# Final-layer attention preparation: when the scratch buffers of `prepare()` are taken and when the index broadcasts are loaded, relative to the hot-node products

A Trainium2 kernel in Tile, reviewed for correctness before it was run.

## The reference

~~~python
import numpy as np
import jax
import jax.numpy as jnp
def _softmax(x, axis=-1):
    return jax.nn.softmax(x, axis=axis)
def _gelu(x):
    return jax.nn.gelu(x, approximate=True)
def _silu(x):
    return jax.nn.silu(x)
def _sigmoid(x):
    return jax.nn.sigmoid(x)
def _layernorm(x, axis=-1, eps=1e-05):
    m = jnp.mean(x, axis=axis, keepdims=True)
    v = jnp.var(x, axis=axis, keepdims=True)
    return (x - m) / jnp.sqrt(v + eps)
def _scatter_add(tgt, idx, src, axis=0):
    return tgt.at[idx].add(src)
def _segment_sum(src, seg, n):
    return jax.ops.segment_sum(src, seg, n)
kernel_name = 'mk_gnn_resnorm_d2_gnn_r16_d9120f'
def setup_inputs(seed: int=0):
    np.random.seed(seed)
    _w = jnp.asarray
    def _rec_inputs():
        import jax
        import jax.numpy as jnp
        _gk = jax.random.key(seed)
        x = -0.0003713 + 1 * jax.random.normal(jax.random.fold_in(_gk, 1), (6250, 256), jnp.float32)
        src = jax.random.randint(jax.random.fold_in(_gk, 2), (100000,), 0, 6250, jnp.int32)
        dst = jnp.minimum((6250 * jax.random.uniform(jax.random.fold_in(_gk, 3), (100000,)) ** 2.0).astype(jnp.int32), 99999)
        _o = jnp.argsort(dst, stable=True)
        src = src[_o]
        dst = dst[_o]
        edge_type_8 = jax.random.randint(jax.random.fold_in(_gk, 12), (100000,), 0, 8, jnp.int32)
        return (x, src, dst, edge_type_8)
    x, src, dst, edge_type_8 = _rec_inputs()
    def _L0_gnn_setup():
        import jax, jax.numpy as jnp
        import numpy as np
        N, E, D, R, L = (3125, 15625, 256, 8, 3)
        key = jax.random.key(seed)
        k = jax.random.split(key, 7)
        scale = 1.0 / np.sqrt(D)
        x = jax.random.normal(k[0], (N, D), dtype=jnp.float32)
        edge_index = jax.random.randint(k[1], (2, E), 0, N, dtype=jnp.int64)
        edge_type = jax.random.randint(k[2], (E,), 0, R, dtype=jnp.int64)
        W_rel = jax.random.normal(k[3], (L, R, D, D), dtype=jnp.float32) * scale
        W_root = jax.random.normal(k[4], (L, D, D), dtype=jnp.float32) * scale
        bias = jax.random.normal(k[5], (L, D), dtype=jnp.float32) * 0.02
        return {'x': x, 'edge_index': edge_index, 'edge_type': edge_type, 'W_rel': W_rel, 'W_root': W_root, 'bias': bias}
    _L0_gnn_all = _L0_gnn_setup()
    _L0_gnn_in = {k: v for k, v in _L0_gnn_all.items() if k in ('W_rel', 'W_root', 'bias')}
    del _L0_gnn_all
    def _L1_gnn_setup():
        import jax, jax.numpy as jnp
        import numpy as np
        N, IN_CH, HEADS, OUT_CH, E = (3125, 256, 4, 64, 50000)
        key = jax.random.key(seed)
        k1, k2, k3, k4, k5 = jax.random.split(key, 5)
        x = jax.random.normal(k1, (N, IN_CH), dtype=jnp.float32)
        edge_index = jax.random.randint(k2, (2, E), 0, N, dtype=jnp.int64)
        bw = float(np.sqrt(6.0 / (IN_CH + HEADS * OUT_CH)))
        ba = float(np.sqrt(6.0 / (HEADS + OUT_CH)))
        weight = jax.random.uniform(k3, (IN_CH, HEADS * OUT_CH), jnp.float32, -bw, bw)
        attn_l = jax.random.uniform(k4, (HEADS, OUT_CH), jnp.float32, -ba, ba)
        attn_r = jax.random.uniform(k5, (HEADS, OUT_CH), jnp.float32, -ba, ba)
        return {'x': x, 'edge_index': edge_index, 'weight': weight, 'attn_l': attn_l, 'attn_r': attn_r}
    _L1_gnn_all = _L1_gnn_setup()
    _L1_gnn_in = {k: v for k, v in _L1_gnn_all.items() if k in ('weight', 'attn_l', 'attn_r')}
    del _L1_gnn_all
    return {'x': x, 'src': src, 'dst': dst, 'edge_type_8': edge_type_8, 'L0_gnn_W_rel': _L0_gnn_in['W_rel'], 'L0_gnn_W_root': _L0_gnn_in['W_root'], 'L0_gnn_bias': _L0_gnn_in['bias'], 'L1_gnn_weight': _L1_gnn_in['weight'], 'L1_gnn_attn_l': _L1_gnn_in['attn_l'], 'L1_gnn_attn_r': _L1_gnn_in['attn_r']}
def reference(x, src, dst, edge_type_8, L0_gnn_W_rel, L0_gnn_W_root, L0_gnn_bias, L1_gnn_weight, L1_gnn_attn_l, L1_gnn_attn_r):
    import jax
    import jax.numpy as jnp
    def _L0_gnn_ref(x, edge_index, edge_type, W_rel, W_root, bias):
        import jax, jax.numpy as jnp
        import numpy as np
        N, E, D, R, L = (3125, 15625, 256, 8, 3)
        src, dst = (edge_index[0], edge_index[1])
        n_layers = W_rel.shape[0]
        for l in range(n_layers):
            xr = jnp.einsum('nd,rde->rne', x, W_rel[l])
            msg = xr[edge_type, src]
            agg = jax.ops.segment_sum(msg, dst, num_segments=x.shape[0])
            x = jax.nn.relu(agg + x @ W_root[l] + bias[l])
        return x
    def _L1_gnn_ref(x, edge_index, weight, attn_l, attn_r):
        import jax, jax.numpy as jnp
        import numpy as np
        N, IN_CH, HEADS, OUT_CH, E = (3125, 256, 4, 64, 50000)
        heads, out_ch = attn_l.shape
        n = x.shape[0]
        xt = jnp.matmul(x, weight).reshape(-1, heads, out_ch)
        row, col = (edge_index[0], edge_index[1])
        alpha_l = jnp.einsum('ehd,hd->eh', xt[row], attn_l)
        alpha_r = jnp.einsum('ehd,hd->eh', xt[col], attn_r)
        alpha = jax.nn.softmax(jax.nn.leaky_relu(alpha_l + alpha_r, 0.01), axis=1)
        tmp = jnp.einsum('nh,nhd->nd', alpha[:n], xt[col[:n]])
        out = jnp.broadcast_to(tmp[:, None, :], (n, heads, out_ch))
        return out.reshape(n, heads * out_ch)
    edge_index = jnp.stack([src, dst])
    x = _layernorm(x + _L0_gnn_ref(x, edge_index, edge_type_8, L0_gnn_W_rel, L0_gnn_W_root, L0_gnn_bias), axis=-1)
    x = _layernorm(x + _L1_gnn_ref(x, edge_index, L1_gnn_weight, L1_gnn_attn_l, L1_gnn_attn_r), axis=-1)
    return x
~~~

## The kernel before

This version deadlocked:

~~~text
DeadlockException: Deadlock detected!
Tile msg_37878 (needed by I-37881, InstDMACopy from kernel.py::508) is waiting for a slot of tag 'msg' (without tag= or offset=, a tile's tag is its name) of pool 'mp' (bufs=7); all of that tag's slots are held by msg_37309, msg_37391, msg_37461, msg_37532, msg_37627, msg_37690, msg_37771.
Tile u0_36943 (needed by I-36944, InstDMACopy from kernel.py::1118) is waiting for a slot of tag 'u0' (without tag= or offset=, a tile's tag is its name) of pool 'hp' (bufs=1); all of that tag's slots are held by u0_36941.
If the tiles on a line above must be live at the same time, raise bufs= for their tag or give some of them another tag.
  line 1748, in kernel: with tile.TileContext(nc) as tc:
~~~

Parts that the change does not touch are left out, as marked.

~~~python
import math
from contextlib import ExitStack
from itertools import chain
import concourse.bass as bass
import concourse.tile as tile
from concourse import bass_isa, mybir
from concourse.bass import ds
from concourse.masks import make_identity
from concourse._compat import with_exitstack
F32 = mybir.dt.float32
I32 = mybir.dt.int32
BF16 = mybir.dt.bfloat16
F32R = mybir.dt.float32r
U8 = mybir.dt.uint8
F16 = mybir.dt.float16
AF = mybir.ActivationFunctionType
ALU = mybir.AluOpType
AX = mybir.AxisListType
PSUM = bass.MemoryType.PSUM
SP = mybir.EngineType.SP
DRAM = bass.MemoryType.DRAM
DVE = mybir.EngineType.DVE
P = 128
EPS = 1e-5
GT = 4
NS = (4, 3)
PAD = 32
MARGIN = 800
CHUNK = 64
HOTS = (128, 192, 192)
FIRST = 32
SELS = 6
LOWS = 3
NEAR = 450
DB = 32
PREP_AT, MARK_AT, PICK_AT, OPEN = 140, 144, 150, 7
PIECE = 6
WB = 32
STEP, SLACK, HOT_US, DENSE_US, TURN_US = 5.0, 3.0, 1.9, 0.432, 0.45
AHEAD = 4
ALL, BOTH, HEAD, HEAVY, MID, END = (0, 1, 2), (1, 2), (0,), (0, 3), (1,), (2,)
LEAD = 10
CALM = 8
BEFORE = 6
GWIN = 256
GK = 8
GCW = 512
class Plan:
# ... lines 49 to 95 left out
    def rows_of(self, n):
        m = self.E * (math.sqrt((n + 1) / self.N) - math.sqrt(n / self.N))
        return math.ceil((m + 5.5 * math.sqrt(m)) / P)
    def high(self, t):
        return max(self.N * ((P * (t + 1) + MARGIN) / self.E) ** 2, 127.0)
    def low(self, t):
        low = self.N * (max(0.0, P * t - MARGIN) / self.E) ** 2 - 1.0
        return max(low, self.base + 1.0) if t >= self.TH else low
# ... lines 104 to 122 left out
):
    nc = tc.nc
    N, D = x.shape
    E = src.shape[0]
    L, R = w_rel.shape[0], w_rel.shape[1]
    H, DH = attn_l.shape
    KC = D // P
    pl = Plan(N, E, R)
    NT, T, CH, WMAX = pl.NT, pl.T, pl.CH, pl.WMAX
    LAST = N - (NT - 1) * P
    assert R * WMAX * KC <= 512 and E >= NT * P and NT <= P and NT % GT <= 1
    const = ctx.enter_context(tc.tile_pool(name="const", bufs=1))
    dram = ctx.enter_context(tc.tile_pool(name="dram", bufs=1, space=DRAM))
    xs = [x] + [dram.tile([N, D], F32, name=f"x{l}") for l in range(1, L)]
    xb = [dram.tile([N, 3 * D], BF16, name="xb0")] + [dram.tile([N + 1, 3 * D], BF16, name=f"xb{l}") for l in range(1, L)]
    flag = const.tile([1, 1], I32, name="flag")
# ... lines 139 to 143 left out
def fast(tc, const, pl, x, xs, xb, src, dst, edge_type, w_rel, w_root, bias, weight,
         attn_l, attn_r, out, flag):
    nc = tc.nc
    N, D = x.shape
    E = src.shape[0]
    L, R = w_rel.shape[0], w_rel.shape[1]
    H, DH = attn_l.shape
    KC = D // P
    NT, T, CH, WMAX = pl.NT, pl.T, pl.CH, pl.WMAX
    KR = KC * R
    with ExitStack() as top:
        tab = top.enter_context(tc.tile_pool(name="tab", bufs=1))
        ident = tab.tile([P, P], F32, name="ident")
        idx = tab.tile([P, CH * P], I32, name="idx")
        key = tab.tile([P, CH * P], BF16, name="key")
        pos = tab.tile([1, CH * P], I32, name="pos")
        iota_p = tab.tile([P, 1], F32, name="iota_p")
        eps = tab.tile([P, 1], F32, name="eps")
        bias_b = tab.tile([P, L, D], F32, name="bias_b")
        w1x = tab.tile([P, KC, D + 2 * H], F32, name="w1x")
        altab = tab.tile([P, NT, H], F32, name="altab")
        al3 = tab.tile([P, 3, NT, H], BF16, name="al3")
        ga = tab.tile([P, NT, H], F32, name="ga")
        hif = tab.tile([P, NT], F32, name="hif")
        dt = tab.tile([P, NT], F32, name="dt")
        yT0 = tab.tile([P, KC, P], F32, name="yT0")
        A = tab.tile([P, NT, CHUNK * R], U8, name="A")
        psi = top.enter_context(tc.tile_pool(name="psi", bufs=1, space=PSUM))
        iota = psi.tile([P, max(R * WMAX, NT * R)], F32, name="iota")
        hd = tab.tile([P, pl.TC], F32, name="hd")
        key1 = tab.tile([P, pl.K1 - pl.THS[-1]], BF16, name="key1")
        first = [t for _, g in pl.order(pl.THS[-1])[:BEFORE] for t in g]
        away = {t: n for n, t in enumerate(sorted(first))}
        idx1 = tab.tile([P, len(away)], I32, name="idx1")
        rel1 = tab.tile([P, len(away)], F32, name="rel1")
        iota16 = tab.tile([P, NT * R], F16, name="iota16")
        dram = top.enter_context(tc.tile_pool(name="lanes", bufs=1, space=DRAM))
        lane = dram.tile([NT * P], I32, name="lane")
        edges = dram.tile([2 * P * P], I32, name="edges")
        cnts = [dram.tile([P, NT * CHUNK * R], U8, name=f"cnts{c}")
                for c in range(max(HOTS) // CHUNK)]
        with tc.tile_pool(name="ps_p", bufs=2, space=PSUM) as ps_p:
            tables(tc, pl, ps_p, src, dst, edge_type, ident, idx, key, pos, iota, iota_p,
                   lane, edges, hd, key1, iota16, hif, dt, flag, R, H)
        y = dram.tile([NT * P, D], F32, name="y")
        hp = top.enter_context(tc.tile_pool(name="hp", bufs=1))
        with ExitStack() as s:
            wp = s.enter_context(tc.tile_pool(name="wp", bufs=1))
            sp = s.enter_context(tc.tile_pool(name="sp", bufs=1))
            xp = s.enter_context(tc.tile_pool(name="xp", bufs=3))
            ps_w = s.enter_context(tc.tile_pool(name="ps_w", bufs=6, space=PSUM))
            ps_d = s.enter_context(tc.tile_pool(name="ps_d", bufs=1, space=PSUM))
            mp = s.enter_context(tc.tile_pool(name="mp", bufs=7))
            op = s.enter_context(tc.tile_pool(name="op", bufs=AHEAD + 2))
            S = [sp.tile([P, KR, n * P + PAD], F32, name=f"S{f}") for f, n in enumerate(NS)]
            keep = {}
            hold = {j: sp.tile([P, D], F32, name=f"hold{j}") for j in sorted(pl.shared(pl.TM))}
# ... lines 201 to 205 left out
            def load_w(l):
                q = nc.sync if l else nc.scalar
                wr = wp.tile([P, KC, R, D], F32, name="wr")
                wo = wp.tile([P, KC, D], F32, name="wo")
# ... lines 210 to 234 left out
def tables(tc, pl, ps_t, src, dst, edge_type, ident, idx, key, pos, iota, iota_p, lane, edges, hd,
           key1, iota16, hif, dt, flag, R, H):
    nc = tc.nc
    E, NT, T, CH, WMAX = pl.E, pl.NT, pl.T, pl.CH, pl.WMAX
    TF = E // P
    with tc.tile_pool(name="prep", bufs=1) as prep:
        make_identity(nc, ident)
        row = prep.tile([P, iota.shape[1]], F32, name="row")
# ... lines 243 to 246 left out
        tn = prep.tile([P, CH], F32, name="tn")
# ... lines 248 to 252 left out
        for i, (a, eng) in enumerate(((src, nc.sync), (dst, nc.scalar), (edge_type, nc.sync))):
            r = prep.tile([P, CH, P], I32, name=f"raw{i}")
# ... lines 255 to 267 left out
            flt.append(prep.tile([P, CH, P], F32, name=f"flt{i}"))
# ... lines 269 to 272 left out
        def turned(o, f, c0, c1):
            pt = ps_t.tile([P, 4 * P], F32, name="pt")
# ... lines 275 to 280 left out
        wm = prep.tile([P, CH], F32, name="wm")
# ... lines 282 to 284 left out
        wn = prep.tile([P, CH], F32, name="wn")
        nc.vector.tensor_scalar(wn, wm, 1.0, None, op0=ALU.add)
        lim = float(pl.N) / float(E) ** 2
        most = prep.tile([P, CH], F32, name="most")
# ... lines 289 to 292 left out
        least = prep.tile([P, CH], F32, name="least")
# ... lines 294 to 298 left out
        lo = prep.tile([P, CH], F32, name="lo")
        lo2 = prep.tile([P, CH], F32, name="lo2")
        base = prep.tile([P, CH], F32, name="base")
        nc.vector.tensor_scalar(base, tn, float(pl.TH) - 0.5, float(pl.base), op0=ALU.is_gt, op1=ALU.mult)
        hi = prep.tile([P, CH], F32, name="hi")
        posf = prep.tile([P, CH], F32, name="posf")
        qt = prep.tile([P, CH], F32, name="qt")
        at = prep.tile([P, CH], F32, name="at")
# ... lines 307 to 312 left out
        def place(o, c0, c1):
# ... lines 314 to 318 left out
            if m0 < m1 and c0 <= m0 < c1:
                up = prep.tile([P, 1], F32, name="up")
                m = prep.tile([P, 1], F32, name="m")
# ... lines 322 to 326 left out
        for c0, c1 in parts:
# ... lines 328 to 341 left out
            pr = ps_t.tile([P, 4 * P], F32, name="pt")
# ... lines 343 to 346 left out
        ph = ps_t.tile([P, 4 * P], F32, name="pt")
# ... lines 348 to 351 left out
        masked = prep.tile([P, 64], F32, name="masked")
# ... lines 353 to 360 left out
        hn_i = prep.tile([P, NT], I32, name="hn_i")
        nc.vector.tensor_scalar(hn_i, idx[:, :NT], 7, None, op0=ALU.arith_shift_right)
        nc.vector.tensor_copy(hif, hn_i)
        hi_i = prep.tile([P, 2, P], I32, name="hi_i")
        pk = prep.tile([P, 2, P], F32, name="pk")
        pl_f = prep.tile([P, 2, P], F32, name="pl_f")
        tail = prep.tile([P, 2, P], F32, name="tail")
        lane_f = prep.tile([P, 2, P], F32, name="lane_f")
# ... lines 369 to 392 left out
        lane_i = prep.tile([P, P], I32, name="lane_i")
# ... lines 394 to 396 left out
        a = prep.tile([P, CH], F32, name="a")
        b = prep.tile([P, CH], F32, name="b")
        bad = prep.tile([P, CH], F32, name="bad")
# ... lines 400 to 426 left out
        tot = prep.tile([P, 1], F32, name="tot")
        one = prep.tile([P, P], F32, name="one")
        nc.vector.memset(one, 1.0)
        nc.vector.tensor_reduce(tot, bad, AX.X, ALU.add)
        pf = ps_t.tile([P, 4 * P], F32, name="pt")
        nc.tensor.matmul(pf[:, 0:1], one, tot, start=True, stop=True)
        nc.vector.tensor_copy(flag, pf[0:1, 0:1])
def fold_weights(tc, mp, w1x, weight, attn_l, attn_r):
    nc = tc.nc
    D = weight.shape[0]
    H, DH = attn_l.shape
    KC = D // P
    nc.sync.dma_start(w1x[:, :, :D], weight.rearrange("(k p) e -> p k e", p=P))
    for i, a in enumerate((attn_r, attn_l)):
        t = mp.tile([P, GT, 3 * D], BF16, name="msg").rearrange("p q d -> p (q d)").bitcast(
# ... lines 442 to 449 left out
def layer(tc, pl, l, final, groups, ready, S, hold, A, hd, key1, edges, cnts, flag, idx, key, pos, iota,
          iota16, ident, load_w, bias_b, x, xs, xb, eps, w1x, altab, y, att, apart, keep, mp, op, xp, hp, ps_w, ps_d, H):
    nc = tc.nc
    N, D = x.shape
    KC = D // P
    R = S[0].shape[1] // KC
    NT = pl.NT
    LAST = N - (NT - 1) * P
    NG = len(groups)
    table = xs[l]
    TH, HOT = pl.THS[l], HOTS[l]
# ... lines 461 to 472 left out
    def onehot(i, groups=groups, TH=TH, HOT=HOT, ahead=False):
        g = groups[i][1]
        w = R * pl.W[g[0] // WB]
        if ahead or split(i):
            oh = op.tile([P, GT, R * pl.WMAX], BF16, name="oh")
# ... lines 478 to 493 left out
    def gather(i):
        g = groups[i][1]
        msg = mp.tile([P, GT, 3 * D], BF16, name="msg")
# ... lines 497 to 511 left out
    def rearranged(ts):
        for a in range(0, len(ts), 64):
            n = min(len(ts), a + 64) - a
            o = idx[:, ts[a]:ts[a] + n]
            t = xp.tile([P, 2 * P], F32, name="moved", tag="xin", bufs=3)
# ... lines 517 to 523 left out
    def sources(i, groups=groups):
        g = groups[i][1]
        so = xp.tile([P, KC, P], F32, name="so", tag="xT", bufs=4).rearrange(
# ... lines 527 to 532 left out
    def matrices(i, so, oh, groups=groups):
# ... lines 534 to 536 left out
        for q in range(0, len(g), 2):
            pb = ps_w.tile([P, 512], F32, name="pw")
# ... lines 539 to 542 left out
            m = xp.tile([P, D], F32, name="m", tag="xres", bufs=2).bitcast(BF16)
# ... lines 544 to 546 left out
    def windows(i, msg, oh):
# ... lines 548 to 553 left out
        for n, (q, t) in enumerate(reversed(list(enumerate(g)))):
            if n % nb == 0:
                pb = ps_w.tile([P, 512], F32, name="pw")
# ... lines 557 to 570 left out
    def add(i, wins, vals):
        f, g = groups[i]
        n = NS[f]
        W = pl.W[g[0] // WB]
# ... lines 575 to 587 left out
    def load_rows(j):
        n = rows(j)
        t = xp.tile([P, D], F32, name="xin", bufs=3)
# ... lines 591 to 595 left out
    def load_residual(j):
        n = rows(j)
        t = xres[j] = xp.tile([P, D], F32, name="xres", tag="xres", bufs=2)
# ... lines 599 to 601 left out
    def turn(t, xT=None):
        pt = ps_w.tile([P, 512], F32, name="pw")
        for k in range(KC):
            nc.tensor.transpose(pt[:, k * P:(k + 1) * P], t[:, k * P:(k + 1) * P], ident)
        if xT is None:
            xT = xp.tile([P, KC, P], F32, name="xT", bufs=4)
# ... lines 608 to 618 left out
    def dense(f, j, xT):
        pd = ps_d.tile([P, 512], F32, name="pd")
# ... lines 621 to 646 left out
    def finish(f, j, pd):
# ... lines 648 to 653 left out
        if not final:
            hb = xp.tile([P, 3, D], BF16, name="hb", tag="yt", bufs=2)
            h = xp.tile([P, D], F32, name="h", bufs=2)
            rest = xp.tile([P, D], F32, name="hr", tag="xres", bufs=2)
# ... lines 658 to 672 left out
        z = xp.tile([P, D], F32, name="h", bufs=2)
        nc.vector.tensor_tensor(z, pd[:, :D], bias_b[:, l], ALU.add)
        nc.vector.scalar_tensor_tensor(z, z, 0.0, xres.pop(j), op0=ALU.max, op1=ALU.add)
        st = xp.tile([P, 6], F32, name="st")
        mv = xp.tile([P, 2], F32, name="mv")
        rs = xp.tile([P, 1], F32, name="rs")
# ... lines 679 to 683 left out
        yt = xp.tile([P, D], F32, name="yt", tag="yt", bufs=2)
# ... lines 685 to 687 left out
    def logits(j, yt):
# ... lines 689 to 695 left out
        pt = ps_w.tile([P, 512], F32, name="pw")
# ... lines 697 to 701 left out
        if j == 0:
            keep["vd"] = xp.tile([P, H], F32, name="vd", bufs=1)
# ... lines 704 to 712 left out
    def thirds(o, v):
        n = v.shape[0]
        r = xp.tile([P, H], F32, name="third", bufs=1)
# ... lines 716 to 719 left out
    def buffer(k, dtype, cols):
        return hp.tile([P, cols], dtype, name=f"u{k}", tag=f"u{k}")
    def build():
        B = 2
# ... lines 724 to 755 left out
    def lists():
        M = CHUNK + 1
        CUT = 20
        room = hp.tile([P, 4096], BF16, name="u3", tag="u3")
# ... lines 760 to 767 left out
        one = hp.tile([P, 1], BF16, name="one")
        wrong = hp.tile([1, 2], F32, name="wrong")
        more = hp.tile([P, P], I32, name="more")
# ... lines 771 to 778 left out
        for chunk in chunks:
            LO, HI = pl.bands[chunk]
            for t0 in range(LO, HI, CUT):
# ... lines 782 to 788 left out
                pc = ps_w.tile([P, 512], F32, name="pw")
# ... lines 790 to 824 left out
        fl = [hp.tile([P, len(ts)], F32, name=f"fl{i}") for i in range(3)]
# ... lines 826 to 857 left out
    def count(chunk, pace=BOTH):
# ... lines 859 to 861 left out
        G = 1 if chunk else 2
# ... lines 863 to 868 left out
        pt = ps_w.tile([P, 512], F32, name="pw")
# ... lines 870 to 881 left out
        LOW = 4
        pairs = [(n, i) for n in nodes for i in range(rows_[n])]
        lows, made = {}, []
        work = hp.tile([P, 4096], BF16, name="u2", tag="u2")
        most = hp.tile([P, max(1, len(many))], F32, name="most")
# ... lines 887 to 893 left out
        for m in range(len(pairs) + SELS - 2):
            if m < len(pairs):
                n, i = pairs[m]
                q = place[n, i]
                if (q // LOW) not in lows:
                    lows[q // LOW] = low_of(len(lows))
                    b = q // LOW * LOW
                    nc.vector.tensor_tensor(
                        lows[q // LOW], iota[:, :P].unsqueeze(1).to_broadcast([P, LOW, P]),
                        lanes[:, b:b + LOW].unsqueeze(2).to_broadcast([P, LOW, P]), ALU.is_equal)
                oh = sel_of(m)
                nc.vector.tensor_scalar(oh, iota16, float(512 * n), keys[:, q:q + 1],
                                        op0=ALU.add, op1=ALU.is_equal)
                made.append((n, i, lows[q // LOW][:, q % LOW], oh))
            if m >= SELS - 2:
                n, i, low, oh = made.pop(0)
                if i == 0:
                    pc = ps_w.tile([P, 512], F32, name="pw")
                nc.tensor.matmul(pc[:, :NT * R], low, oh, start=(i == 0), stop=(i == rows_[n] - 1))
                if i == rows_[n] - 1:
                    c = n - nodes[0]
# ... lines 915 to 919 left out
            turns += 1
            if turns >= 2 and (m < SELS - 2 or i == rows_[n] - 1):
                turns = 0
                yield pace
# ... lines 924 to 926 left out
        over = hp.tile([P, 2], F32, name="over")
        nc.vector.tensor_reduce(over[:, 0:1], most, AX.X, ALU.max)
        nc.vector.tensor_scalar(over[:, 1:2], over[:, 0:1], 255.5, None, op0=ALU.is_gt)
        ones = hp.tile([P, 1], F32, name="ones")
        nc.vector.memset(ones, 1.0)
        pc = ps_w.tile([P, 512], F32, name="pw")
# ... lines 933 to 935 left out
    def products(l):
        B = GT
        C = CHUNK * R
        assert C == 512
        cs = range(HOTS[l] // CHUNK)
        table = xs[l]
        loads = [range(a, min(a + B, NT)) for a in range(0, NT, B)][::-1]
        units = [(m, c) for m in range(len(loads)) for c in cs]
        room = A.rearrange("p j s -> p (j s)")
        sums = [room[:, c * 4 * KC * C:(c + 1) * 4 * KC * C].bitcast(F32).rearrange(
# ... lines 946 to 949 left out
        def load_counts(m):
            js = loads[m]
            for c in cs:
                nc.sync.dma_start(kept[m % 2][:, c * B * C:c * B * C + len(js) * C],
                                  cnts[c][:, js[0] * C:(js[-1] + 1) * C])
        def stored(m):
            return keep["layer"] == l or keep["stored"][l - 1].issuperset(loads[m])
        def load(m):
            js = loads[m]
            assert stored(m)
            keep["loaded"] = tick[0]
            t = ts[m] = mp.tile([P, GT, 3 * D], BF16, name="msg").rearrange(
                "p q d -> p (q d)").bitcast(F32)[:, :B * D].rearrange("p (q d) -> p q d", d=D)
            full = len(js) if js[-1] < NT - 1 or LAST == P else len(js) - 1
            if full < len(js):
                nc.vector.memset(t[:, full], 0.0)
                nc.sync.dma_start(t[:LAST, full], table[(js[0] + full) * P:N, :])
            if full:
                assert full in (1, GT)
                nc.sync.dma_start(t[:, :full], table[js[0] * P:(js[0] + full) * P, :].rearrange(
                    "(p t) d -> p t d", p=P))
        def split_rows(m):
            g = len(loads[m])
            t = ts.pop(m)
            keep["loaded"] = None
            top, rest = tops[m] = buffer(0, F32R, B * D), buffer(1, F32R, B * D)
            nc.scalar.copy(top[:, :g * D], t[:, :g].rearrange("p t d -> p (t d)"))
            return lambda: nc.vector.tensor_tensor(rest[:, :g * D], t[:, :g].rearrange("p t d -> p (t d)"),
                                    top[:, :g * D], ALU.subtract)
        def cast(n):
            m, c = units[n]
            g = len(loads[m])
            cn = cns[n] = buffer(2 + n % 2, F32R, B * C)
            nc.scalar.copy(cn[:, :g * C], kept[m % 2][:, c * B * C:c * B * C + g * C])
        def multiply(n, k):
            m, c = units[n]
            ph = ps_w.tile([P, 512], F32, name="pw")
            g = len(loads[m])
            for part in tops[m]:
                for i in range(g):
                    nc.tensor.matmul(
                        ph[:, :C], part[:, i * D + k * P:i * D + (k + 1) * P],
                        cns[n][:, i * C:(i + 1) * C], start=(i == 0 and part is tops[m][0]),
                        stop=(i == g - 1 and part is tops[m][1]))
            left[l] -= 1
            return ph
        def add_up(n, k, ph):
# ... lines 997 to 1002 left out
        load_counts(0)
        while not stored(0):
            yield HEAD
        load(0)
# ... lines 1007 to 1010 left out
        for n, (m, c) in enumerate(units):
            more = m + 1 < len(loads)
            yield HEAVY
            ph = multiply(n, 0)
            yield MID
            if c == 0 and more:
                load_counts(m + 1)
            if n + 1 < len(units):
# ... lines 1019 to 1023 left out
            yield MID
            if c == len(cs) - 2 and more:
                while not stored(m + 1):
                    yield HEAD
                load(m + 1)
            less = split_rows(m + 1) if c == len(cs) - 1 and more else None
            if less and keep["late"]():
                less = less()
# ... lines 1032 to 1035 left out
            if c == len(cs) - 1 and keep["layer"] == l and not keep["late"]():
                yield HEAD
        while not {3, 4} <= set(keep["cleared"][l]):
            yield HEAD
        for c in cs:
# ... lines 1041 to 1046 left out
        yield HEAD
    al3, ga, hif, yT0, lane, dst, iota_p, dt = att
    pending, opn = [], []
    def destinations():
        DH, W = D // H, KC * P
        vd3, xt, s2, work, ohd = keep["more"]
        low, high = halves(A)
        while "vd" not in keep:
            yield
            yield
        yp = work[:, :H * (W + DB)]
        nc.vector.memset(yp, 0.0)
        for k in range(KC):
            nc.scalar.copy(
                yp.rearrange("p (h q) -> p h q", q=W + DB)[:, :, k * P:k * P + DB],
                yT0[:, k, :DB].unsqueeze(1).to_broadcast([P, H, DB]))
        thirds(vd3, keep["vd"])
        yield
        yield
        pz = ps_w.tile([P, 512], F32, name="pw")
# ... lines 1067 to 1071 left out
        yield
        nc.scalar.copy(xt, pz[:, :DH])
        yield
        half = (NT + 1) // 2
        for t0 in (0, half):
            while keep.get("high", 0) < min(t0 + half, NT):
                yield
                yield
            pb = ps_w.tile([P, 512], F32, name="pw")
            g = min(half, NT - t0)
            for u in range(g):
                nc.tensor.matmul(pb[:, u * 3 * H:(u + 1) * 3 * H], high[:, (t0 + u) * P:(t0 + u + 1) * P],
                                 vd3.rearrange("p c h -> p (c h)"), start=True, stop=True)
            yield
            nc.vector.tensor_reduce(
                s2[:, t0:t0 + g], pb[:, :g * 3 * H].rearrange("p (t c h) -> p t h c", c=3, h=H),
                AX.X, ALU.add)
            if t0 == 0:
                yield
        keep["s2"] = s2
        yield
        nc.vector.tensor_tensor(ohd, iota[:, :DB].unsqueeze(1).to_broadcast([P, NT, DB]),
                                dt.unsqueeze(2).to_broadcast([P, NT, DB]), ALU.is_equal)
        keep["ohd"] = True
    def prepare():
        low, high = halves(A)
        DH = D // H
        room, work = buffer(2, F32, 2048), buffer(3, F32, 2048)
        at = [0]
        def piece(n, dtype=F32):
# ... lines 1102 to 1105 left out
        v3 = piece(OPEN * 3 * H // 2, BF16).rearrange("p (n c h) -> p n c h", n=OPEN, c=3)
        vd3 = piece(3 * H // 2, BF16).rearrange("p (c h) -> p c h", c=3)
        xt, s2 = piece(DH), piece(NT * H).rearrange("p (t h) -> p t h", h=H)
        ohd = piece(NT * DB // 2, BF16).rearrange("p (t d) -> p t d", d=DB)
        keep["att"] = mask, v3, xt, ohd
        keep["more"] = vd3, xt, s2, work, ohd
        B = 4
        parts = [range(a, min(a + B, NT)) for a in range(0, NT, B)]
        wide = [range(a, min(a + 2 * B, NT)) for a in range(0, NT, 2 * B)]
        def numbers(js, a):
            t = buffer(0, I32, GT * D)
            n = len(js) * P
            nc.sync.dma_start(t[:, :n], a[js[0] * P:js[0] * P + n].partition_broadcast(P))
            return js[0] * P, n, t
        def marks(o, first, n, t):
            for c in range(0, n, 512):
                g = min(512, n - c)
                nc.vector.tensor_scalar(o[:, first + c:first + c + g], t[:, c:c + g], iota_p, None,
                                        op0=ALU.is_equal)
        loads = [(js, a) for a in (lane, dst) for js in wide]
        ints = [numbers(*loads.pop(0)) for _ in range(3)]
        while any(left) or step[0] < MARK_AT:
            yield
        def mark(o):
            marks(o, *ints.pop(0))
            if loads:
                ints.append(numbers(*loads.pop(0)))
        for _ in wide:
            mark(low)
            yield
            yield
        while step[0] < PICK_AT:
            yield
        assert summed and not pending
        split3(nc, xp, al3.rearrange("p c j h -> p c (j h)"), altab.rearrange("p j h -> p (j h)"))
        for m, js in enumerate(parts):
            if m % 2 == 1 or m == len(parts) - 1:
                mark(high)
                keep["high"] = js[-1] + 1
            t = buffer(1, F32, GT * D)
            hot = t[:, :len(js) * NT].rearrange("p (a b) -> p a b", b=NT)
            nc.vector.tensor_tensor(
                hot, iota[:, :NT].unsqueeze(1).to_broadcast([P, len(js), NT]),
                hif[:, js[0]:js[-1] + 1].unsqueeze(2).to_broadcast([P, len(js), NT]),
                ALU.is_equal)
            todo = []
            for j0 in range(js[0], js[-1] + 1, 2):
                n = min(2, js[-1] + 1 - j0)
                pb = ps_w.tile([P, 512], F32, name="pw")
                for u in range(n):
                    for c in range(3):
                        nc.tensor.matmul(
                            pb[:, u * NT * H:(u + 1) * NT * H],
                            low[:, (j0 + u) * P:(j0 + u + 1) * P],
                            al3[:, c].rearrange("p j h -> p (j h)"),
                            start=(c == 0), stop=(c == 2))
# ... lines 1162 to 1171 left out
            yield
        while "ohd" not in keep:
            yield
        nc.vector.tensor_tensor(ga, ga, keep["s2"], ALU.add)
        yield
    last = {}
    for (f, j), i in ready.items():
        if f == 0 or j not in late:
            last[j] = (i, f)
    fetch = {}
# ... lines 1182 to 1186 left out
    held, turned, xTs = {}, [], {}
    ohs, sos, mats = keep.pop("next", None) or ([], {}, {})
    ohs += [onehot(i) for i in range(len(ohs), min(AHEAD, NG))]
    fin, log = [], []
    def jobs():
        yield from build()
        built.append(True)
        while tick[0] < FIRST:
            yield HEAD
        for m in range(len(xs)):
            for c in range(HOTS[m - 1] // CHUNK if m else 0, HOTS[m] // CHUNK):
                yield from count(c)
            yield from products(m)
        while True:
            yield ()
    def light():
        waits = keep.get("loaded")
        return (spent[0] < STEP * step[0] + SLACK or late_hot()
                or waits is not None and tick[0] - waits >= 3)
    def late_hot():
        return left[l] * 1.2 > last_step - step[0]
    def work(place, free=False):
        if step[0] >= NG - CALM and not final or partial(step[0]):
            return
        if place in want[0] and (want[0] != HEAVY or free or light()):
            n = sum(left)
            want[0] = next(job)
            if sum(left) < n:
                spent[0] += HOT_US
    def length(i):
        g = groups[i][1]
        w = R * pl.W[g[0] // WB] / 2400
        return len(g) * KC * (3 * max(0.026, w) * (1 + partial(i)) if split(i) else 4 * w)
    want, step, spent = keep["want"], [0], [12.0 if l else 0.0]
    keep["layer"], keep["late"] = l, late_hot
    last_step = ready[1, 0] - 6 - 4 * (l == 0)
# ... lines 1223 to 1235 left out
    for i in range(NG + 5):
        ahead = final and i >= PREP_AT
        if ahead:
            next(prep, None)
        step[0] = i
        tick[0] += 1
        if l or i >= 4:
            next(keep["side"], None)
        spent[0] = max(spent[0], STEP * i)
        if l == 0 and keep.get("apart") or l == 1 and i > 1:
            for k in range(2):
                a = (pl.TM, pl.THS[-1])[k]
                if l == 0:
                    a = max(a, min(t for f, g in groups[:i] for t in g if f == k))
                b = keep["moved"][k]
                if b - a >= 64 or l and b > a:
                    keep["moved"][k] = max(a, b - 64)
                    rearranged(list(range(keep["moved"][k], b)))
                    break
        work(0)
        for j in sorted(fetch.get(i, []), reverse=True):
            held[j] = load_rows(j)
# ... lines 1258 to 1264 left out
        if i == NG - 2 and not final:
            o, so, m = keep["next"]
            m[0] = matrices(0, so.pop(0), o[0], pl.order(pl.THS[l + 1]))
        for f, j, pd in fin:
            closing.append(finish(f, j, pd))
# ... lines 1270 to 1321 left out
def layernorm(nc, pool, o, z, n, eps, tag):
    st = pool.tile([P, n, 6], F32, name=f"st_{tag}")
    mv = pool.tile([P, n, 2], F32, name=f"mv_{tag}")
    rs = pool.tile([P, n], F32, name=f"rs_{tag}")
# ... lines 1326 to 1333 left out
def store(nc, out, o, j0, g):
    N = out.shape[0]
    NT = (N + P - 1) // P
# ... lines 1337 to 1343 left out
def softmax(nc, a, s, m, g, H):
# ... lines 1345 to 1350 left out
    nc.vector.tensor_tensor(a, a, m.unsqueeze(2).to_broadcast([P, g, H]), ALU.mult)
def halves(A):
    v = A.rearrange("p j s -> p (j s)").bitcast(BF16)
    n = v.shape[1] // 2
    return v[:, n:], v[:, :n]
def split3(nc, pool, o, v):
    r = pool.tile(list(v.shape), F32, name="rest", bufs=1)
# ... lines 1358 to 1362 left out
def attention(tc, pl, opn, A, ga, att, ident, eps, y, out, H):
    nc = tc.nc
    NT = pl.NT
    D = y.shape[1]
    DH = D // H
    NL = len(opn)
# ... lines 1369 to 1372 left out
    G = 7
# ... lines 1374 to 1376 left out
    with ExitStack() as s:
        q1 = s.enter_context(tc.tile_pool(name="q1", bufs=1))
        q2 = s.enter_context(tc.tile_pool(name="q2", bufs=2))
        q3 = s.enter_context(tc.tile_pool(name="q3", bufs=len(parts)))
        ps_2 = s.enter_context(tc.tile_pool(name="ps_2", bufs=5, space=PSUM))
        ps_3 = s.enter_context(tc.tile_pool(name="ps_3", bufs=2, space=PSUM))
        ygs = []
        for js in parts:
            t = q3.tile([P, G, D], F32, name="yg")
# ... lines 1386 to 1388 left out
        sc = q1.tile([P, NT, H], F32, name="sc")
        C = NL * 3 * H
        U = 512 // C
        for t0 in range(0, NT, U):
            g = min(U, NT - t0)
            pg = ps_2.tile([P, 512], F32, name="p2")
# ... lines 1395 to 1398 left out
            sel = q2.tile([P, U, NL, 3 * H], F32, name="sel")
# ... lines 1400 to 1406 left out
        a = q1.tile([P, NT, H], F32, name="a")
        m = q1.tile([P, NT], F32, name="m")
        softmax(nc, a, sc, m, NT, H)
        bn = q1.tile([P, NT, H, DB], F32, name="bn")
# ... lines 1411 to 1415 left out
        def weighted(c):
            js = parts[c]
            g = len(js)
            bt = q2.tile([P, G, P], F32, name="bt")
            for u0 in range(0, g, 4):
                n = min(4, g - u0)
                pb = ps_2.tile([P, 512], F32, name="p2")
# ... lines 1423 to 1426 left out
            po = pos[c] = ps_3.tile([P, 512], F32, name="p3")
# ... lines 1428 to 1436 left out
        def measured(js, z):
            g = len(js)
            st = q2.tile([P, G, 6], F32, name="st")
            mv = q2.tile([P, G, 2], F32, name="mv")
# ... lines 1441 to 1445 left out
        def rooted(js, mv):
            rs = q2.tile([P, G], F32, name="rs")
            nc.scalar.activation(rs[:, :len(js)], mv[:, :len(js), 1], AF.Sqrt, bias=eps)
            return rs
        def scaled(js, mv, rs):
            g = len(js)
            nb = q2.tile([P, G], F32, name="nb")
# ... lines 1453 to 1456 left out
        def normed(js, z, rs, nb):
            g = len(js)
            o = q2.tile([P, G, D], F32, name="o")
# ... lines 1460 to 1480 left out
def general(tc, x, src, dst, edge_type, w_rel, w_root, bias, weight, attn_l, attn_r, out):
    nc = tc.nc
    N, D = x.shape
    E = src.shape[0]
    L, R = w_rel.shape[0], w_rel.shape[1]
    H, DH = attn_l.shape
    KC = D // P
    NT = (N + P - 1) // P
    NP = NT * P
    EB = P * GK
    NB = (E + EB - 1) // EB
    NFB = E // EB
    TP = (E - NFB * EB) // GK
    assert TP * GK == E - NFB * EB
    LAST = N - (NT - 1) * P
    AW = NP + GWIN
    TW = D + H
    CW = GCW
    with ExitStack() as ctx:
        const = ctx.enter_context(tc.tile_pool(name="gconst", bufs=1))
        dram = ctx.enter_context(tc.tile_pool(name="gdram", bufs=1, space=DRAM))
        ident = const.tile([P, P], F32, name="gident")
        make_identity(nc, ident)
        iota = const.tile([P, GWIN], F32, name="giota")
        nc.gpsimd.iota(iota, pattern=[[1, GWIN]], base=0, channel_multiplier=0,
                       allow_small_or_imprecise_dtypes=True)
        eps = const.tile([P, 1], F32, name="geps")
        nc.vector.memset(eps, EPS)
        bias_sb = const.tile([P, L, KC], F32, name="gbias")
        with nc.allow_non_contiguous_dma("768 biases"):
            nc.scalar.dma_start(bias_sb, bias.rearrange("l (k p) -> p l k", p=P))
        xr = dram.tile([N * R, D], F32, name="xr")
        tab = dram.tile([N, TW], F32, name="gtab")
        tab_l = dram.tile([N, H], F32, name="gtab_l")
        agg_pool = ctx.enter_context(tc.tile_pool(name="aggp", bufs=1))
        agg = agg_pool.tile([P, KC, AW], F32, name="agg")
# ... lines 1517 to 1526 left out
        with ExitStack() as s:
            idxp = s.enter_context(tc.tile_pool(name="gidxp", bufs=1))
            wp = s.enter_context(tc.tile_pool(name="gw", bufs=1))
            p2 = s.enter_context(tc.tile_pool(name="gp2", bufs=2))
            ps_t = s.enter_context(tc.tile_pool(name="gps_t", bufs=2, space=PSUM))
            ps_m = s.enter_context(tc.tile_pool(name="gps_m", bufs=3, space=PSUM))
            ps_w = s.enter_context(tc.tile_pool(name="gps_w", bufs=2, space=PSUM))
            idx = idxp.tile([P, NB, GK], I32, name="gidx_t")
            rel = idxp.tile([P, NB, GK], F32, name="grel")
            lo_i = idxp.tile([P, NB], I32, name="glo_i")
            more_i = idxp.tile([P, NB], I32, name="gmore_i")
# ... lines 1538 to 1544 left out
            with tc.tile_pool(name="gprep", bufs=1) as prep:
                ty = prep.tile([P, NB, GK], I32, name="gty")
                dsti = prep.tile([P, NB, GK], I32, name="gdsti")
# ... lines 1548 to 1553 left out
                mm = prep.tile([P, 2, NB], F32, name="gmm")
                mx = prep.tile([P, 2, NB], F32, name="gmx")
                tmp = prep.tile([P, NB, GK], F32, name="gtmp")
# ... lines 1557 to 1574 left out
            def dense(l, wr, wo):
                for c in range((NP + CW - 1) // CW):
# ... lines 1577 to 1579 left out
                    xT = p2.tile([P, KC, CW], F32, name="gxT")
                    if l == 0:
                        xin = p2.tile([P, CW // P, D], F32, name="gxin")
                        load_x(xin, n0 // P, nt)
                        for t in range(nt):
                            pt = ps_t.tile([P, KC, P], F32, name="gpt")
# ... lines 1586 to 1592 left out
                    for o in range(KC):
                        pr = ps_m.tile([P, CW], F32, name="gpm")
# ... lines 1595 to 1598 left out
                    for t in range(nt):
                        j = n0 // P + t
                        rows = P if j < NT - 1 else LAST
                        st = p2.tile([P, R, D], F32, name="gst")
                        for q in range(R // 2):
                            pm = ps_m.tile([P, CW], F32, name="gpm")
# ... lines 1605 to 1613 left out
            def edges():
                with tc.For_i(0, NB) as b:
# ... lines 1616 to 1618 left out
                    ib = p2.tile([P, GK], I32, name="gib")
                    rb = p2.tile([P, GK], F32, name="grb")
                    nc.vector.tensor_copy(ib, idx[:, ds(b, 1), :].rearrange("p b k -> p (b k)"))
                    nc.vector.tensor_copy(rb, rel[:, ds(b, 1), :].rearrange("p b k -> p (b k)"))
                    msg = p2.tile([P, GK, D], F32, name="gmsg")
# ... lines 1624 to 1627 left out
                    with tc.For_i(0, more + 1) as i:
                        at = nc.s_assert_within(lo + i * GWIN, 0, NP - 1)
                        oh = p2.tile([P, GK, GWIN], F32, name="goh")
# ... lines 1631 to 1633 left out
                        pw = ps_w.tile([P, KC, GWIN], F32, name="gpw")
# ... lines 1635 to 1641 left out
            for l in range(L):
                wr = wp.tile([P, KC, R, D], F32, name="gwr")
                wo = wp.tile([P, KC, D], F32, name="gwo")
# ... lines 1645 to 1650 left out
        hold = ctx.enter_context(tc.tile_pool(name="ghold", bufs=1))
        q1 = ctx.enter_context(tc.tile_pool(name="gq1", bufs=1))
        q2 = ctx.enter_context(tc.tile_pool(name="gq2", bufs=2))
        ps_a = ctx.enter_context(tc.tile_pool(name="gps_a", bufs=2, space=PSUM))
        w_sb = hold.tile([P, KC, D], F32, name="gw_sb")
        nc.sync.dma_start(w_sb, weight.rearrange("(k p) e -> p k e", p=P))
        attn = hold.tile([P, 2, D], F32, name="gattn")
        for i, a in enumerate((attn_l, attn_r)):
            nc.sync.dma_start(attn[:, i], a.rearrange("h d -> (h d)").partition_broadcast(P))
        y = hold.tile([P, NT, D], F32, name="gy")
        gidx = hold.tile([P, 2, NT], I32, name="ggidx")
        for i, a in enumerate((src, dst)):
            ei = q1.tile([NT, P], I32, name="gei")
            ef = q1.tile([NT, P], F32, name="gef")
# ... lines 1665 to 1669 left out
            pe = ps_a.tile([P, NT], F32, name="gpe")
            nc.tensor.transpose(pe, ef, ident[:NT, :NT])
            nc.vector.tensor_copy(gidx[:, i], pe)
        for j in range(NT):
            rows = P if j < NT - 1 else LAST
            xin = q2.tile([P, 1, D], F32, name="gxin2")
            load_x(xin, j, 1)
            hT = q2.tile([P, KC, P], F32, name="ghT")
# ... lines 1678 to 1680 left out
            z = q2.tile([P, 1, D], F32, name="gz")
            ph = ps_a.tile([P, KC, P], F32, name="gph")
# ... lines 1683 to 1686 left out
            py = ps_a.tile([P, KC, P], F32, name="gph")
            for k in range(KC):
                nc.tensor.transpose(py[:, k], y[:, j, k * P:(k + 1) * P], ident)
            yT = q2.tile([P, KC, P], F32, name="gyT")
            nc.scalar.copy(yT, py)
            px = ps_a.tile([P, D], F32, name="gpx")
            for k in range(KC):
                nc.tensor.matmul(px, yT[:, k], w_sb[:, k], start=(k == 0), stop=(k == KC - 1))
            tb = q2.tile([P, TW], F32, name="gtb")
            nc.scalar.copy(tb[:, :D], px)
            pr = q2.tile([P, 2, D], F32, name="gpr")
            al = q2.tile([P, H], F32, name="gal")
# ... lines 1699 to 1705 left out
        for j in range(NT):
            gx = q2.tile([P, 1, TW], F32, name="ggx")
            ga = q2.tile([P, 1, H], F32, name="gga")
# ... lines 1709 to 1714 left out
            sc = q2.tile([P, 1, H], F32, name="gs")
            a = q2.tile([P, 1, H], F32, name="ga_")
            m = q2.tile([P, 1], F32, name="gm")
            nc.vector.tensor_tensor(sc, ga, gx[:, :, D:], ALU.add)
            softmax(nc, a, sc, m, 1, H)
            pd = q2.tile([P, 1, H, DH], F32, name="gpd")
            td = q2.tile([P, 1, DH], F32, name="gtd")
# ... lines 1722 to 1728 left out
            o = q2.tile([P, 1, D], F32, name="go")
            layernorm(nc, q2, o, pd.rearrange("p g h d -> p g (h d)"), 1, eps, "gb")
            store(nc, out, o, j, 1)
_INS = ["x", "src", "dst", "edge_type_8", "L0_gnn_W_rel", "L0_gnn_W_root", "L0_gnn_bias",
        "L1_gnn_weight", "L1_gnn_attn_l", "L1_gnn_attn_r"]
def kernel(**inputs):
# ... lines 1735 to 1740 left out
    for name in _INS:
        a = _np.ascontiguousarray(inputs[name])
        arrays[f"in_{name}_dram"] = a
        args.append(nc.dram_tensor(f"in_{name}_dram", a.shape, mybir.dt.from_np(a.dtype),
                                   kind="ExternalInput").ap())
    shape = inputs["x"].shape
    args.append(nc.dram_tensor("out_0_dram", shape, F32, kind="ExternalOutput").ap())
# ... lines 1748 to 1752 left out
~~~

## The change

The last layer overlaps the preparation of the attention tables with the end of the hot-node products, and both use the four scratch tags `u0` to `u3`. The change holds back the first index broadcasts until the products have at most five matmul groups left. By then the last `top`/`rest` pair of `products` has already been taken. The two work areas `room` and `work`, and a third broadcast, are taken only once all products are done, and `destinations()` unpacks its views after `vd` exists. This is meant to remove the slot deadlock while still queueing the first loads early.

~~~diff
--- before.py
+++ after.py
@@ -1048,13 +1048,13 @@
     al3, ga, hif, yT0, lane, dst, iota_p, dt = att
     pending, opn = [], []
     def destinations():
         DH, W = D // H, KC * P
-        vd3, xt, s2, work, ohd = keep["more"]
-        low, high = halves(A)
         while "vd" not in keep:
             yield
             yield
+        vd3, xt, s2, work, ohd = keep["more"]
+        low, high = halves(A)
         yp = work[:, :H * (W + DB)]
         nc.vector.memset(yp, 0.0)
         for k in range(KC):
             nc.scalar.copy(
@@ -1094,8 +1094,28 @@
                                 dt.unsqueeze(2).to_broadcast([P, NT, DB]), ALU.is_equal)
         keep["ohd"] = True
     def prepare():
         low, high = halves(A)
+        B = 4
+        parts = [range(a, min(a + B, NT)) for a in range(0, NT, B)]
+        wide = [range(a, min(a + 2 * B, NT)) for a in range(0, NT, 2 * B)]
+        def numbers(js, a):
+            t = buffer(0, I32, GT * D)
+            n = len(js) * P
+            nc.sync.dma_start(t[:, :n], a[js[0] * P:js[0] * P + n].partition_broadcast(P))
+            return js[0] * P, n, t
+        def marks(o, first, n, t):
+            for c in range(0, n, 512):
+                g = min(512, n - c)
+                nc.vector.tensor_scalar(o[:, first + c:first + c + g], t[:, c:c + g], iota_p, None,
+                                        op0=ALU.is_equal)
+        loads = [(js, a) for a in (lane, dst) for js in wide]
+        while left[l] > 5:
+            yield
+        ints = [numbers(*loads.pop(0)) for _ in range(2)]
+        while any(left) or step[0] < MARK_AT:
+            yield
+        ints.append(numbers(*loads.pop(0)))
         DH = D // H
         room, work = buffer(2, F32, 2048), buffer(3, F32, 2048)
         at = [0]
         def piece(n, dtype=F32):
@@ -1108,25 +1128,8 @@
         xt, s2 = piece(DH), piece(NT * H).rearrange("p (t h) -> p t h", h=H)
         ohd = piece(NT * DB // 2, BF16).rearrange("p (t d) -> p t d", d=DB)
         keep["att"] = mask, v3, xt, ohd
         keep["more"] = vd3, xt, s2, work, ohd
-        B = 4
-        parts = [range(a, min(a + B, NT)) for a in range(0, NT, B)]
-        wide = [range(a, min(a + 2 * B, NT)) for a in range(0, NT, 2 * B)]
-        def numbers(js, a):
-            t = buffer(0, I32, GT * D)
-            n = len(js) * P
-            nc.sync.dma_start(t[:, :n], a[js[0] * P:js[0] * P + n].partition_broadcast(P))
-            return js[0] * P, n, t
-        def marks(o, first, n, t):
-            for c in range(0, n, 512):
-                g = min(512, n - c)
-                nc.vector.tensor_scalar(o[:, first + c:first + c + g], t[:, c:c + g], iota_p, None,
-                                        op0=ALU.is_equal)
-        loads = [(js, a) for a in (lane, dst) for js in wide]
-        ints = [numbers(*loads.pop(0)) for _ in range(3)]
-        while any(left) or step[0] < MARK_AT:
-            yield
         def mark(o):
             marks(o, *ints.pop(0))
             if loads:
                 ints.append(numbers(*loads.pop(0)))
~~~

## The check

The check is the build for the chip, then a run in the instruction-level simulator with its race detector on. The run must end, and the outputs must be finite and agree with the reference within bounds. The ways it can end:

A. it passes
B. a data race: two accesses to the same memory (SBUF, PSUM or DRAM) that nothing orders, a PSUM bank conflict among them
C. a semaphore race: a wait that different increments can meet, or an increment or clear that is not ordered with a wait and can change what the wait sees
D. deadlock or hang: instructions wait on each other for ever, whether the build finds the cycle, the simulator stops, or the run times out
E. NaN or inf turns up in an output or on the way
F. wrong values: finite, but they differ from the reference by more than the check allows
G. a read of memory that was never written or still holds another tile's data, or an access out of bounds
H. the build refuses the kernel: no space, an operand or instruction that the hardware rules do not allow, or a check of the builder such as low-precision accumulation
I. the chip stops the program with an error

## The review, before the run

**Slots of `u0` (one buffer).** `split_rows` takes `buffer(0, F32R, B * D)` for `top`, and `numbers` takes `buffer(0, I32, GT * D)`. With `HOTS[2] = 192` there are three chunks, so each load has 3 × KC = 6 `multiply` calls. `left[l]` falls to 5 only after the first multiply of the last load, and its `split_rows` comes earlier in the code. So `while left[l] > 5` does put every `top` ahead of the index tiles. The old cycle was: index tile, then `marks`, then the casts out of `A`, then multiply, then a later `top`. That cycle is cut.

**What remains on `u0`.** `ints = [numbers(*loads.pop(0)) for _ in range(2)]` still writes two tiles of a one-slot tag back to back.
- The first DMA cannot start before the last `top` is released, which is after five more multiplies.
- The second cannot start before `marks` has read the first. That code comes after `while any(left) or step[0] < MARK_AT: yield`.
- These are the same two positions as in the reported pair, `u0_36941` holding and `u0_36943` waiting.

Both DMAs are on `nc.sync`. Whether the schedule survives depends on whether other sync DMAs may pass a DMA that waits for a slot.

**Evidence from the old report.** It names two waiters: the gather's DMA (`msg`) and the `numbers` DMA (`u0`). If every engine ran ahead freely, row loads (`xin`, 3 buffers), residual loads (`xres`, 2) and one-hots (`oh`, 6) should also have filled their tags and been listed. Their absence suggests that work behind a blocked instruction on the same queue largely stays behind it.

**Consequence for this version.** Five multiplies at the late pace (`left[l] * 1.2`) take about six steps. Row loads, residual loads and `yt` stores traced in those steps may lie behind the waiting index DMA if they are on the sync queue. `finish` needs `xres`, and `yt` has two buffers. A stalled `finish` holds up VectorE, then the window matmuls, then the multiplies that must end before `top` is released. That closes a cycle. If ready sync DMAs may pass, no cycle is left and the build succeeds. The queues used by `load_residual` and by the `yt` store are not shown.

**`u2`/`u3`.** `cast` uses `buffer(2 + n % 2, ...)`. `room` and `work` are now taken after `any(left)` is false, so they follow every cast. Safe.

**`u1`.** `rest` precedes `t = buffer(1, F32, GT * D)`. Safe.

**`A`.** Three chunks of sums take 3 × 4096 = 12288 bytes. `low` starts at 49 × 256 = 12544, so `marks(low)` does not touch the sums. `high` overlaps them, but `assert summed and not pending` precedes the first `mark(high)`. That point is reached at the same step as before.

**`keep["more"]`.** `destinations` now reads it after `vd`. `vd` comes from `logits(0)`, and tile 0 needs the hot sums. `prepare` will have passed `any(left)` by then. Safe as far as shown.

**`keep["att"]`.** It is now set later than step 140. A hidden reader in the open-tile path that runs before the products end would raise a KeyError at build. This cannot be closed from the visible lines.

**Load counts.** `loads` has 14 entries, 7 for `lane` and 7 for `dst`. There are 7 `mark(low)` calls and 7 `mark(high)` calls (m = 1, 3, 5, 7, 9, 11, 12). 2 + 1 + 11 loads match 14 pops. Widths are at most 8 × 128 = 1024 = GT·D. Safe.

**Races and numerics.** Tile orders the accesses that the change moves, and the arithmetic is untouched. The rest of this version has not yet been shown to run in the simulator, so a small risk remains.

**Least trusted place:** the two `numbers` DMAs issued on a one-slot tag while `top` is live and their readers are several steps away.

Chances: A 36%, B 3%, C 1%, D 45%, E 1%, F 4%, G 2%, H 7%, I 1%.

Forecast: D

## The result

The version deadlocked.

~~~text
DeadlockException: Deadlock detected!
Tile u0_37759 (needed by I-37760, InstDMACopy from kernel.py::1104) is waiting for a slot of tag 'u0' (without tag= or offset=, a tile's tag is its name) of pool 'hp' (bufs=1); all of that tag's slots are held by u0_37688.
If the tiles on a line above must be live at the same time, raise bufs= for their tag or give some of them another tag.
  line 1751, in kernel: with tile.TileContext(nc) as tc:
~~~

## The repair

A later version passed the same check. Against the failing version:

~~~diff
--- before.py
+++ after.py
@@ -27,19 +27,19 @@
 PAD = 32
 MARGIN = 800
 CHUNK = 64
 HOTS = (128, 192, 192)
 FIRST = 32
 SELS = 6
 LOWS = 3
 NEAR = 450
 DB = 32
-PREP_AT, MARK_AT, PICK_AT, OPEN = 140, 144, 150, 7
+PREP_AT, PICK_AT, OPEN = 143, 150, 7
 PIECE = 6
 WB = 32
 STEP, SLACK, HOT_US, DENSE_US, TURN_US = 5.0, 3.0, 1.9, 0.432, 0.45
 AHEAD = 4
 ALL, BOTH, HEAD, HEAVY, MID, END = (0, 1, 2), (1, 2), (0,), (0, 3), (1,), (2,)
 LEAD = 10
 CALM = 8
 BEFORE = 6
 GWIN = 256
@@ -1091,66 +1091,62 @@
         keep["s2"] = s2
         yield
         nc.vector.tensor_tensor(ohd, iota[:, :DB].unsqueeze(1).to_broadcast([P, NT, DB]),
                                 dt.unsqueeze(2).to_broadcast([P, NT, DB]), ALU.is_equal)
         keep["ohd"] = True
     def prepare():
         low, high = halves(A)
         B = 4
         parts = [range(a, min(a + B, NT)) for a in range(0, NT, B)]
-        wide = [range(a, min(a + 2 * B, NT)) for a in range(0, NT, 2 * B)]
-        def numbers(js, a):
-            t = buffer(0, I32, GT * D)
+        while any(left) or step[0] < PREP_AT:
+            yield
+        slots = buffer(0, I32, GT * D)
+        loads = [(js, a) for a in (lane, dst) for js in parts]
+        ints = []
+        def numbers():
+            if not loads:
+                return
+            js, a = loads.pop(0)
             n = len(js) * P
-            nc.sync.dma_start(t[:, :n], a[js[0] * P:js[0] * P + n].partition_broadcast(P))
-            return js[0] * P, n, t
-        def marks(o, first, n, t):
-            for c in range(0, n, 512):
-                g = min(512, n - c)
-                nc.vector.tensor_scalar(o[:, first + c:first + c + g], t[:, c:c + g], iota_p, None,
-                                        op0=ALU.is_equal)
-        loads = [(js, a) for a in (lane, dst) for js in wide]
-        while left[l] > 5:
-            yield
-        ints = [numbers(*loads.pop(0)) for _ in range(2)]
-        while any(left) or step[0] < MARK_AT:
-            yield
-        ints.append(numbers(*loads.pop(0)))
+            t = slots[:, len(loads) % 2 * B * P:len(loads) % 2 * B * P + n]
+            nc.sync.dma_start(t, a[js[0] * P:js[0] * P + n].partition_broadcast(P))
+            ints.append((js[0] * P, n, t))
+        def mark(o):
+            at, n, t = ints.pop(0)
+            nc.vector.tensor_scalar(o[:, at:at + n], t, iota_p, None, op0=ALU.is_equal)
+            numbers()
+        numbers()
+        numbers()
         DH = D // H
         room, work = buffer(2, F32, 2048), buffer(3, F32, 2048)
         at = [0]
         def piece(n, dtype=F32):
             v = room[:, at[0]:at[0] + n]
             at[0] += n
             return v if dtype is F32 else v.bitcast(dtype)
         mask = piece(NT * OPEN).rearrange("p (t n) -> p t n", n=OPEN)
         v3 = piece(OPEN * 3 * H // 2, BF16).rearrange("p (n c h) -> p n c h", n=OPEN, c=3)
         vd3 = piece(3 * H // 2, BF16).rearrange("p (c h) -> p c h", c=3)
         xt, s2 = piece(DH), piece(NT * H).rearrange("p (t h) -> p t h", h=H)
         ohd = piece(NT * DB // 2, BF16).rearrange("p (t d) -> p t d", d=DB)
         keep["att"] = mask, v3, xt, ohd
         keep["more"] = vd3, xt, s2, work, ohd
-        def mark(o):
-            marks(o, *ints.pop(0))
-            if loads:
-                ints.append(numbers(*loads.pop(0)))
-        for _ in wide:
+        yield
+        for _ in parts:
+            yield
             mark(low)
-            yield
-            yield
         while step[0] < PICK_AT:
             yield
         assert summed and not pending
         split3(nc, xp, al3.rearrange("p c j h -> p c (j h)"), altab.rearrange("p j h -> p (j h)"))
         for m, js in enumerate(parts):
-            if m % 2 == 1 or m == len(parts) - 1:
-                mark(high)
-                keep["high"] = js[-1] + 1
+            mark(high)
+            keep["high"] = js[-1] + 1
             t = buffer(1, F32, GT * D)
             hot = t[:, :len(js) * NT].rearrange("p (a b) -> p a b", b=NT)
             nc.vector.tensor_tensor(
                 hot, iota[:, :NT].unsqueeze(1).to_broadcast([P, len(js), NT]),
                 hif[:, js[0]:js[-1] + 1].unsqueeze(2).to_broadcast([P, len(js), NT]),
                 ALU.is_equal)
             todo = []
             for j0 in range(js[0], js[-1] + 1, 2):
                 n = min(2, js[-1] + 1 - j0)
@@ -1232,21 +1228,21 @@
     if final:
         nc.vector.memset(altab, 0.0)
     closing = []
     def close():
         for c in closing[:]:
             if next(c, True):
                 closing.remove(c)
     for i in range(NG + 5):
         ahead = final and i >= PREP_AT
+        step[0] = i
         if ahead:
             next(prep, None)
-        step[0] = i
         tick[0] += 1
         if l or i >= 4:
             next(keep["side"], None)
         spent[0] = max(spent[0], STEP * i)
         if l == 0 and keep.get("apart") or l == 1 and i > 1:
             for k in range(2):
                 a = (pl.TM, pl.THS[-1])[k]
                 if l == 0:
                     a = max(a, min(t for f, g in groups[:i] for t in g if f == k))
~~~

## Which parts matter

Each of these was run through the same check:

- only the part of the repair at lines 1145 to 1147 (from `if m % 2 == 1 or m == len(parts) - 1:`) of the failing version: was refused by the build ("IndexError: pop from empty list /   line 228, in fast: opn = layer( /   line 1308, in layer: next(prep, None)")
- only the part of the repair at lines 1241 to 1243 (from `if ahead:`) of the failing version: deadlocked, as before
- the repair without its part at lines 36 to 36 (from `PREP_AT, MARK_AT, PICK_AT, OPEN = 140, 144, 150, 7`) of the failing version: passed the check
- the repair without its part at lines 1145 to 1147 (from `if m % 2 == 1 or m == len(parts) - 1:`) of the failing version: produced NaN or inf ("NonfiniteError: the PE array's copy of I-38640's weights has 16 nan elements, 0.09765625%")
- the repair without its part at lines 1241 to 1243 (from `if ahead:`) of the failing version: passed the check

## Why

**Where the message points.** Line 1104 of the failing version is the `nc.sync.dma_start` in `numbers`. The waiter is therefore an index tile from `t = buffer(0, I32, GT * D)`. Tag `u0` has one slot, and tiles of one tag are first written in code order, so the holder u0_37688 is the `u0` tile just before it in code.

**Order in the code.** Call the index tiles #1, #2, and so on.
- The last `top` of `split_rows` takes `u0`. Up to five `multiply` calls that read it are still to be traced when `while left[l] > 5` lets go.
- #1 and #2 are then taken back to back, and #3 comes after `any(left)`.
- The first `mark(low)` reads #1 and takes #4, the second reads #2 and takes #5, and so on. For k of 3 or more, #k+1 is taken in call k-2, while #k is read only in call k.

From #2 on, every index tile is thus first written, in code, before the last reader of the tile that held its slot; #1 is too if any of those `multiply` calls is left. Three loads are outstanding on one slot. The distance also spans the change from `low` to `high`. The 7 `lane` loads use up the 7 low calls, so #8 to #10 are taken in calls 5 to 7. #8 is read only beyond `while step[0] < PICK_AT`.

**The wait.** The holder comes first, the waiter second, and the holder's remaining reader third. The waiter needs the slot that this reader releases. For a deadlock, the reader must in turn need something ordered behind the waiter. The message does not name that link. Later DMAs on the same `nc.sync` queue are the likely one.

**Which pair.** #1 and #2 come from one list comprehension. Two neighbouring calls of the old comprehension were two numbers apart in the earlier message (36941, 36943). Here the gap is 71, so the pair is not #1 and #2. It is the last `top` with #1, #2 with #3, or a later neighbouring pair. Nothing shown decides between these.

**What cures it.** The rewritten start of `prepare()` takes one `slots` tile, after `any(left)` is false. Every reader of the last `top` is then already in code before it. All index loads go into two 512-element halves of that tile, and 2 × 512 = 1024 = `GT * D`. The count `len(loads) % 2` alternates the halves. `mark` calls `numbers()` only after its `tensor_scalar` has read the half to be refilled. There are two loads for two halves, and no `u0` tile is taken in the marking loops. This cures the order rather than silencing the check.

**What the partial runs say.**
- Without the `PREP_AT`/`MARK_AT` line the repair still passed, so the cure does not need that line.
- Moving `step[0] = i` alone still deadlocked, and the repair passed without it. It is not needed either.
- `mark(high)` on every `m` is no cure. Alone it makes 7 + 13 marks against 14 loads, which gives the `pop from empty list`. It is the companion of the narrower loads. Without it only 7 of the 13 `dst` pieces are marked, 28 of 49 tiles, while `keep["high"]` still rises to 49. `destinations` then multiplies with unmarked blocks. The 16 NaN elements at 0.09765625% fit one 128 × 128 weight block.

By elimination the cure lies in the rewritten block. Its single tile and its later start were not separated. Keeping the wide loads, starting after `any(left)` and taking each tile only after the previous one is marked might also do (not run).

## On a chip

The build refused the kernel while it was allocating slots, so no program reached a chip. The Trainium skill's page Debugging Trainium Hangs lists an unsatisfiable set of dependencies or semaphore waits as a cause of hangs, so the same cycle written with hand-made waits would be expected to hang there; that was not run.

## The review in hindsight

The forecast was right. The deciding step was counting what remains on `u0` after the change: "still writes two tiles of a one-slot tag back to back", and "The first DMA cannot start before the last `top` is released, which is after five more multiplies." Both show a tile written before the reader that frees its slot.

The account stopped too early. It named the first two `numbers` calls as "the same two positions as in the reported pair". The new numbers, 71 apart, show that the pair is not those two. It may be the last `top` with the first index tile, from which the review built its cycle, or a later pair, which it did not examine.

The load loop was closed under "Load counts" with "Safe", because 14 loads match 14 pops. That count is right but says nothing about depth. `ints.append(numbers(*loads.pop(0)))` before the first `mark` makes three tiles outstanding on one slot, and `mark` keeps it at three while loads remain. The `dst` tiles taken in the last low calls also wait across `while step[0] < PICK_AT`. Both could be read from the code.

## What to carry to other kernels

When loads are prefetched into pool tiles, count how many tiles of the tag are first written before the oldest one is last read, and compare that with `bufs`. Matching pushes with pops does not answer this. Delaying only the first request need not help while a later tile is still written ahead of the reader that frees its slot. When the width of a load changes, recount every place that consumes one: here changing only the marks gave an empty-list error in one run, and changing the loads without the `high` marks gave NaN in another.
